# A change to a kernel

A Trainium2 kernel in raw Bass. Each change is traced through the code before it is run; then its result is given, and at the end why.

## The inputs

The reference program's inputs, by name, type and shape:

~~~text
x: float32 [4, 1024, 256]
ctx_1024: float32 [4, 77, 256]
mask_BxS_ff1: float32 [4, 1024]
mask_BxS2_ik0: int32 [4, 77]
L0_xattn_Ws: float32 [256, 256]
L0_xattn_W: float32 [256, 256]
L0_xattn_w: float32 [256, 1]
L0_xattn_b: float32 [1, 256]
L0_xattn_Wcw: float32 [1, 256]
L0_xattn_bcw: float32 [1]
L0_xattn_Wcb: float32 [1, 256]
L0_xattn_bcb: float32 [1]
L0_ffn_gate: float32 [256, 8]
L0_ffn_W1: float32 [8, 256, 1024]
L0_ffn_b1: float32 [8, 1024]
L0_ffn_W2: float32 [8, 1024, 256]
L0_ffn_b2: float32 [8, 256]
L0_ffn_Ws1: float32 [256, 1024]
L0_ffn_bs1: float32 [1024]
L0_ffn_Ws2: float32 [1024, 256]
L0_ffn_bs2: float32 [256]
~~~

## The kernel

This version passes the check below. Parts that the changes do not touch are left out, as marked.

~~~python
from contextlib import ExitStack
import concourse.bass as bass
from concourse import mybir
F32 = mybir.dt.float32
F32R = mybir.dt.float32r
BF16 = mybir.dt.bfloat16
I32 = mybir.dt.int32
U32 = mybir.dt.uint32
ALU = mybir.AluOpType
ACT = mybir.ActivationFunctionType
AX = mybir.AxisListType
P = 128
BANK = 512
EPS = 1e-5
NEG = 1e30
PAD = -3.0e38
CAP_FACTOR = 1.0
MIN_CAP = 8
RSQRT_MAGIC = 1597463007.0
FIRST_BIT = 29
BASE, TOP = 16512, 229344
EARLY_PAIR, LATE_SPLIT = 8, 8
FIRST_DIRECT = (4, 3, 3, 3, 2, 2, 2, 2)
AHEAD = 3
LAG = 2
LIST_FILL = (2, 3)
SPLIT_TERMS = ((1, 0), (0, 1), (0, 0))
ROUTE_PLACES = FIRST_BIT + 1 + 4
def tanh_blocks(B, UPB, C, T, G):
    rows = -(-T // G)
    blocks = []
    def block(units, k):
        pieces = [(r, G * k + r, c) for r in range(G) if G * k + r < T for c in range(C)]
        if len(units) == 1 or len(pieces) <= G:
            blocks.append((units, k, pieces))
        else:
            for c in range(C):
                blocks.append((units, k, [p for p in pieces if p[2] == c]))
    for bb in range(B):
        pair = tuple(range(bb * UPB, (bb + 1) * UPB))
        early = EARLY_PAIR if bb == 0 else 0
        late = LATE_SPLIT if bb == B - 1 else rows
        for k in range(early):
            block(pair[:1], k)
        for k in range(early, late):
            block(pair, k)
        for unit in pair[1:]:
            for k in range(early):
                block((unit,), k)
        for unit in pair:
            for k in range(late, rows):
                block((unit,), k)
    return blocks
def direct_pieces(n, units, pieces):
    if n < len(FIRST_DIRECT):
        return FIRST_DIRECT[n]
    if len(units) > 1:
        return 1 if n % 3 == 0 and len(pieces) > 2 else 0
    return 1
def work_order(blocks, B, UPB, C, M, J, E, XB, NH):
    UNITS = B * UPB
    LAST = len(blocks)
    va, vb = UNITS - 2, UNITS - 1
    passes = len(SPLIT_TERMS) * C
    order, slots = [], {}
    starts = [min(n for n in range(LAST) if UPB * bb in blocks[n][0]) for bb in range(B)]
    ends_at = {v: max(n for n in range(LAST) if v in blocks[n][0]) for v in range(UNITS)}
    def at_slots(base, places, stages):
        for place, steps in zip(places, stages, strict=True):
            slots.setdefault(base + place, []).extend(steps)
    def pre(v):
        return [[("x_stats", v)], [("x_guess", v), ("x_newton", v)], [("x_norm", v)], [("x_turn", v, c) for c in range(C)],
                [("x_turned", v, c) for c in range(C)], *[[("project", v, co)] for co in range(C)],
                *[[("feat", v, co)] for co in range(C)]]
    def tail(v):
        return [[("rho_out", v)], [("rho_turn", v)], [("att_shift", v)], [("att_exp", v)], [("weigh", v, 0)],
                [("weigh", v, 1), ("gate_in", v)], [("gates", v)], [("y_guess", v), ("y_newton", v)],
                [("y_norm", v), ("store_xn2", v)], [("y_turn", v, c) for c in range(C)],
                *[[("y_turned", v, c)] for c in range(C)], [("whole", v)], [("logits", v)],
                [("logits_out", v), ("logits_turn", v)], [("logits_shift", v)]]
    def probs_of(v):
        return [[("logits_exp", v)], [("router", v)]]
    def down_ends(v):
        steps = [("down_end", v, half) for half in range(2)]
        steps.append(("store_out", v))
        if v + XB < UNITS:
            steps.append(("load_x", v + XB))
        return steps
    first = pre(0)
    for steps in first[:2]:
# ... lines 91 to 95 left out
    for steps in first[2:5]:
        order.extend(steps)
    order += [("txt_bias", co) for co in range(C)]
    for steps in first[5:]:
# ... lines 100 to 106 left out
        before = starts[bb - 1]
# ... lines 108 to 119 left out
        begin, step = (starts[bb] + 15, 2.0) if bb + 1 < B else (starts[bb] + 14, 1.6)
# ... lines 121 to 126 left out
    def add(n):
        order.append(("add", n))
# ... lines 129 to 139 left out
    filler = [slots[n] for n in sorted(slots)]
    def fill(n=1):
        for _ in range(n):
            if filler:
                order.extend(filler.pop(0))
    def late_ffn(v):
        steps = []
        for m in range(M + 1):
            if m < M:
                steps.append([("up", v, m, 0, passes), ("gelu", v, m)])
            if m > 0:
                steps += [[("down", v, m - 1, 0, J // 2)], [("down", v, m - 1, J // 2, J)]]
        steps.append(down_ends(v))
        return steps
    filler += late_ffn(va) + late_ffn(vb)
    def split(ex):
        return [step for name in ("w1", "w2") for step in (("split_hi", name, ex), ("split_lo", name, ex))]
    end = tail(vb)
    end[7] = [("y_guess", vb), ("y_newton_last", vb)]
    order += [*end[0], *end[1], *end[2], ("att_exp", vb), ("logits_exp", va), *end[4], *end[5], *end[6], ("router", va), *end[7]]
    fill(5)
    for steps in (end[8], end[9]):
        order += steps
    fill(1)
    order += [*end[10], *end[11], *end[13]]
    fill(2)
    order += [("exp_again",), *end[12], *end[14], *end[15], ("logits_exp", vb)]
    fill(1)
    order += [("router", vb)]
    order += [("values",), ("load_expert", 0), *split(0), ("load_expert", 1)]
    for hf in range(NH):
        order += [("probs_turn", hf), ("probs_out", hf)]
    for bit in range(FIRST_BIT, -1, -1):
        order += [("count", bit), ("total", bit)]
        fill()
        order.append(("decide", bit))
    order += [("above",), ("total_above",)]
    fill()
    order.append(("left",))
    for name in ("equal", "chosen"):
        order += [("ranks", name), ("rank_total", name)]
        fill()
        order.append(("ranked", name))
    order.append(("slots_turn",))
    fill()
    order.append(("slots",))
    for ex in range(2):
        order.append(("mark", ex))
        fill(LIST_FILL[ex])
        for q in range(4):
            order += [("mark_slots", ex, q), ("list", ex, q)]
        order += [("listed", ex), ("fold", ex), ("folded", ex), ("gather", ex)]
    order.append(("load_b2",))
    def turn_gathered(ex):
        return [step for c in range(C) for step in (("g_turn", ex, c), ("g_hi", ex, c), ("g_lo", ex, c))]
    def up(ex, m):
        return [("e_up", ex, m), ("e_gelu", ex, m), ("e_hi", ex, m), ("e_lo", ex, m)]
# ... lines 197 to 201 left out
    for ex in range(E):
# ... lines 203 to 223 left out
def xattn_moe_kernel(nc, x, ctx_rows, ctx_mask, Ws, W, w, b, Wcw, bcw, Wcb, bcb,
                     gate, W1, b1, W2, b2, Ws1, bs1, Ws2, bs2, out, xn2_dram):
    B, S, D = x.shape
    T = ctx_rows.shape[1]
    E, _, H = W1.shape
    C = D // P
    M = H // P
    TOK = BANK
    J = TOK // P
    UPB = S // TOK
    UNITS = B * UPB
    NTOK = B * S
    NT = NTOK // P
    CAP = max(MIN_CAP, int(CAP_FACTOR * NTOK / E))
    A = CAP // P
    G = 4
    I = -(-T // G)
    R = G * I
    ZB, XB, UR = 4, 6, 4
    WIDTH = UPB * TOK
    JT = P // E
    NH = NT // JT
    HC = 4
    NL = 3
    assert D % P == 0 and CAP == TOK and I <= 32 and NT % JT == 0 and NH == 2 and UNITS % 2 == 0 and P % E == 0
    with ExitStack() as ctx:
        cursor = [BASE]
        def sb(name, shape, dt=F32, at=None):
            n = 1
            for k in shape[1:]:
                n *= k
            where = cursor[0] if at is None else at
            if at is None:
                cursor[0] += -(-n * (2 if dt == BF16 else 4) // 32) * 32
            return nc.alloc_sbuf_tensor_at(name, shape, dt, offset=where)
# ... lines 259 to 266 left out
        ident = sb("ident", [P, P])
        ones = sb("ones", [P, P])
        same_expert = sb("same_expert", [P, P])
        earlier_tile = sb("earlier_tile", [P, P])
# ... lines 271 to 277 left out
        NV = M * E + M + 4 * C
# ... lines 279 to 289 left out
        sm = sb("sm", [P, 2, 8, J])
        wb = sb("wb", [P, 2, 2, J])
        lg = sb("lg", [P, UNITS, J, E])
        lg_t = sb("lg_t", [P, 2, P])
        spare = sb("spare", [P, 2])
        probs = sb("probs", [P, NT, E])
        pt = sb("pt", [P, NH * P])
        eq = sb("eq", [P, NH * P])
        gt = sb("gt", [P, NH * P])
        scan = sb("scan", [P, NH * P])
        cur = sb("cur", [P, 4], I32)
        okbit = sb("okbit", [P, 2], I32)
        cnt = sb("cnt", [P, 8])
        off = sb("off", [P, NH])
        picked = sb("picked", [P, P])
        idx = sb("idx", [P, NL, A], I32)
        score = sb("score", [P, NL, A])
        first = cursor[0]
        z = sb("z", [P, ZB, G * C * TOK])
        feat = sb("feat", [P, 2, C, WIDTH])
        xn1 = sb("xn1", [P, J, D])
        xn2 = sb("xn2", [P, 2, J, D])
        tr_x = sb("tr_x", [P, C, TOK])
# ... lines 313 to 333 left out
        V = 5
# ... lines 335 to 362 left out
        banks = [ctx.enter_context(nc.psum_tensor(f"bank{i}", [P, BANK], F32)) for i in range(8)]
        RHO, UP, DOWN, MISC = (0, 1), (2, 3), (4, 5), (6, 7)
        va, vb = UNITS - 2, UNITS - 1
        LIST, SLOTS = MISC
        TOTAL = RHO[0]
        tot_ps = banks[TOTAL]
        SUM = {0: (4, 5), 1: (0, 1)}
# ... lines 370 to 372 left out
        LAST = len(blocks)
        batch_end = [max(n for n in range(LAST) if blocks[n][0][0] // UPB == bb) for bb in range(B)]
        unit_end = [max(n for n in range(LAST) if v in blocks[n][0]) for v in range(UNITS)]
        order = work_order(blocks, B, UPB, C, M, J, E, XB, NH)
        EMPTIES = {
            "vec_out": lambda: UP[0], "txt_t": lambda c: DOWN[c], "txt_bias": lambda co: UP[co],
            "wide_out": lambda i: DOWN[i], "x_turned": lambda v, c: MISC[c], "feat": lambda v, co: MISC[co],
            "rho_out": lambda v: RHO[v % 2], "att_shift": lambda v: MISC[0], "y_turned": lambda v, c: MISC[c],
            "logits_out": lambda v: MISC[0], "logits_shift": lambda v: MISC[1], "gelu": lambda v, m: UP[m % 2],
            "down_end": lambda v, half: DOWN[half], "probs_out": lambda hf: MISC[hf], "decide": lambda bit: TOTAL,
            "left": lambda: TOTAL, "ranked": lambda name: TOTAL, "slots": lambda: MISC[0], "listed": lambda ex: LIST,
            "folded": lambda ex: SLOTS, "g_lo": lambda ex, c: MISC[c], "e_gelu": lambda ex, m: UP[m % 2],
        }
        BY_DMA = ("load_x", "load_expert", "load_b2", "store_xn2", "store_out", "gather", "scatter")
        count, at = {}, {}
        for step in order:
            kind, args = step[0], step[1:]
            if kind in BY_DMA:
                continue
            name = f"bank{EMPTIES[kind](*args)}_empty" if kind in EMPTIES else kind
# ... lines 393 to 396 left out
        done_sem = {name: ctx.enter_context(nc.semaphore(name)) for name in count}
        final = {step[:3]: step for step in order if step[0] in ("up", "down")}
        def done(*step):
            name, n = at[step]
            return done_sem[name], n
        def signal(*step):
            return done_sem[at[step][0]]
        def semaphore(name):
            return ctx.enter_context(nc.semaphore(name))
        bank_empty = [done_sem[f"bank{i}_empty"] for i in range(8)]
        loaded = {name: semaphore(f"ld_{name}") for name in
# ... lines 408 to 410 left out
        xn2_stored = [semaphore(f"xn2_stored{v}") for v in range(UNITS)]
        stored = [semaphore(f"stored{v}") for v in range(UNITS)]
        gathered = [semaphore(f"gathered{k}") for k in range(2)]
        scattered = semaphore("scattered")
        consts = semaphore("consts")
        CONSTS = 11
        vector_link, pool_link = semaphore("vector_link"), semaphore("pool_link")
# ... lines 418 to 424 left out
        for name, src in vec_sources:
# ... lines 426 to 428 left out
        def x_rows(v):
            return x[v // UPB, (v % UPB) * TOK:(v % UPB + 1) * TOK, :].rearrange("(j p) d -> p j d", p=P)
        def bias_of(units, t, c):
            return txt_bias[:, c, units[0] // UPB * T + t:units[0] // UPB * T + t + 1]
        def feat_of(units, c):
            first = units[0] % UPB * TOK
            return feat[:, units[0] // UPB % 2, c, first:first + len(units) * TOK]
        block = ctx.enter_context(nc.Block())
        @block.sync
        def _(e):
# ... lines 439 to 442 left out
            for name, src in vec_sources:
                e.dma_start(vec_rows[col[name]:col[name] + src.shape[0], :], src).then_inc(loaded[name], 16)
            e.dma_start(mask_i, ctx_mask.rearrange("b t -> (b t)").partition_broadcast(P)).then_inc(loaded["mask"], 16)
            e.dma_start(bc[:, 0:1], bcw.partition_broadcast(P)).then_inc(loaded["bcw"], 16)
# ... lines 447 to 454 left out
            for step in order:
# ... lines 456 to 461 left out
                elif kind == "store_out":
                    v, = args
                    rows = out[v // UPB, (v % UPB) * TOK:(v % UPB + 1) * TOK, :]
                    e.wait_ge(*done("down_end", v, 0))
                    e.wait_ge(*done("down_end", v, 1))
                    e.dma_start(rows.rearrange("(j p) d -> p j d", p=P), x_ring[:, v % XB]).then_inc(stored[v], 16)
                elif kind == "load_x":
# ... lines 469 to 471 left out
                elif kind == "load_expert":
                    ex, = args
                    if ex == 0:
                        e.wait_ge(*done("router", vb))
                        e.wait_ge(*done("tanh", LAST - 1))
                        e.wait_ge(*done("rho", LAST - 1))
                        e.wait_ge(*done("y_turned", vb, C - 1))
                        e.wait_ge(xn2_stored[vb], 16)
                    else:
                        e.wait_ge(*done("split_lo", "w1", ex - 1))
# ... lines 482 to 490 left out
        def _(e):
            used = [0] * 8
            sums, begun = {}, set()
            left = {(v, r): sum(p[0] == r for units, _, pieces in blocks if v in units for p in pieces)
                    for v in range(UNITS) for r in range(G)}
            def take(bank):
                if used[bank]:
                    e.wait_ge(bank_empty[bank], used[bank])
                used[bank] += 1
                return banks[bank]
            def turn_four(dst, src, c):
                for j in range(J):
                    ins = e.transpose(dst[:, j * P:(j + 1) * P], src[:, j, c * P:(c + 1) * P], ident[:])
                return ins
            for step in order:
# ... lines 506 to 530 left out
                elif kind == "x_turn":
                    v, c = args
                    e.wait_ge(*done("x_norm", v))
                    turn_four(take(MISC[c]), xn1, c).then_inc(signal(*step), 1)
                elif kind == "project":
                    v, co = args
# ... lines 537 to 578 left out
                elif kind == "y_turn":
                    v, c = args
                    e.wait_ge(*done("y_norm", v))
                    turn_four(take(MISC[c]), xn2[:, v % 2], c).then_inc(signal(*step), 1)
                elif kind == "logits":
                    v, = args
# ... lines 585 to 596 left out
                elif kind == "logits_turn":
                    v, = args
                    e.wait_ge(*done("logits_out", v))
                    e.transpose(take(MISC[1])[:, 0:P], lg_t[:, v % 2], ident[:]).then_inc(signal(*step), 1)
                elif kind == "up":
                    v, m, first, end = args
# ... lines 603 to 619 left out
                        dst = take(DOWN[half]) if m == 0 and j % 2 == 0 else banks[DOWN[half]]
                        ins = e.matmul(dst[:, j % 2 * D:(j % 2 + 1) * D], u[:, m % UR, j * P:(j + 1) * P], ws2_sb[:, m, :],
                                       start=m == 0 and j % 2 == 0, stop=m == M - 1, skip_group_check=True)
                    ins.then_inc(signal(*step), 1)
                elif kind == "probs_turn":
                    hf, = args
                    e.wait_ge(*done("router", vb))
                    e.transpose(take(MISC[hf])[:, 0:P], probs[:, hf * JT:(hf + 1) * JT, :].rearrange("p t e -> p (t e)"),
                                ident[:]).then_inc(signal(*step), 1)
                elif kind in ("total", "total_above"):
                    if kind == "total":
                        e.wait_ge(*done("count", *args))
                    else:
                        e.wait_ge(*done("above"))
                    e.matmul(take(TOTAL)[:, 0:1], same_expert[:], cnt[:, 0:1], start=True, stop=True).then_inc(signal(*step), 1)
                elif kind == "rank_total":
                    e.wait_ge(*done("ranks", *args))
                    e.wait_ge(*done("earlier"))
                    dst = take(TOTAL)
                    e.matmul(dst[:, 0:1], earlier_tile[:], cnt[:, 2:3], start=True, stop=True)
                    e.matmul(dst[:, 1:2], same_expert[:], cnt[:, 2:3], start=True, stop=False)
                    e.matmul(dst[:, 1:2], earlier_tile[:], cnt[:, 3:4], start=False, stop=True).then_inc(signal(*step), 1)
                elif kind == "slots_turn":
                    e.wait_ge(*done("ranked", "chosen"))
                    dst = take(MISC[0])
                    for hf in range(NH):
                        ins = e.transpose(dst[:, hf * P:(hf + 1) * P], scan[:, hf * P:(hf + 1) * P], ident[:])
                    ins.then_inc(signal(*step), 1)
                elif kind == "list":
                    ex, q = args
                    e.wait_ge(*done("mark", ex))
                    e.wait_ge(*done("mark_slots", ex, q))
                    dst = take(LIST) if q == 0 else banks[LIST]
                    for tile in range(q * NT // 4, (q + 1) * NT // 4):
                        g = tile % G
                        ins = e.matmul(dst[32 * g:32 * g + 32, 0:P], pick[:, tile, :], onehot[:, tile, :],
                                       start=tile < G, stop=tile >= NT - G)
                    ins.then_inc(signal(*step), 1)
                elif kind == "fold":
                    ex, = args
                    e.wait_ge(*done("listed", ex))
                    e.matmul(take(SLOTS)[:, 0:V * A], picked[:], fold[:, 0:V * A], start=True,
                             stop=True).then_inc(signal(*step), 1)
                elif kind == "g_turn":
                    ex, c = args
                    e.wait_ge(gathered[ex % 2], 16 * A * (ex // 2 + 1))
                    turn_four(take(MISC[c]), xg[:, ex % 2], c).then_inc(signal(*step), 1)
                elif kind == "e_up":
                    ex, m = args
# ... lines 669 to 694 left out
        def _(e):
            for step in order:
                kind, args = step[0], step[1:]
                if kind == "tanh":
# ... lines 699 to 714 left out
                    e.wait_ge(*done("add", n))
                    e.activation(part, part, ACT.Tanh).then_inc(signal(*step), 1)
                elif kind == "att_exp":
                    v, = args
# ... lines 719 to 742 left out
                elif kind == "split_hi":
# ... lines 744 to 746 left out
                    if ex == 1:
                        e.wait_ge(*done(*final["up", vb, M - 1]))
                        e.wait_ge(*done(*final["down", vb, M - 1]))
                        e.wait_ge(stored[va], 16)
                        e.wait_ge(stored[vb], 16)
                    elif ex > 1:
                        e.wait_ge(*done("e_down", ex - 2, M - 1))
                    e.activation(parts[:, 0], raw[:], ACT.Copy).then_inc(signal(*step), 1)
                elif kind == "g_hi":
                    ex, c = args
                    e.wait_ge(*done("g_turn", ex, c))
                    if ex < 2:
                        e.wait_ge(*done(*final["up", va, M - 1]))
                        e.wait_ge(*done(*final["up", vb, M - 1]))
                        e.wait_ge(*done("logits", vb))
                    else:
                        e.wait_ge(*done("e_up", ex - 2, M - 1))
                    e.activation(xg_s[:, ex % 2, 0, c, :], banks[MISC[c]][:], ACT.Copy).then_inc(signal(*step), 1)
                elif kind == "e_gelu":
                    ex, m = args
# ... lines 767 to 780 left out
        def _(e):
            linked = 0
            def link(ins):
                nonlocal linked
                linked += 1
                ins.then_inc(pool_link, 1)
            e.memset(ident[:], 0.0).then_inc(consts, 1)
            e.wait_ge(consts, 1)
            e.affine_select(out=ident[:], in_=ident[:], compare_op=ALU.not_equal, fill=1.0, base=0, pattern=[[-1, P]],
                            channel_multiplier=1).then_inc(consts, 1)
            e.memset(ones[:], 1.0).then_inc(consts, 1)
            e.memset(spare[:], 0.0).then_inc(consts, 1)
# ... lines 793 to 795 left out
            e.iota(iota_slot[:], [[1, P]], base=0, channel_multiplier=0,
                   allow_small_or_imprecise_dtypes=True).then_inc(consts, 1)
            e.iota(iota_a[:], [[1, A]], base=0, channel_multiplier=0,
                   allow_small_or_imprecise_dtypes=True).then_inc(consts, 1)
            e.iota(tok_part[:], [[0, 2]], base=0, channel_multiplier=1,
                   allow_small_or_imprecise_dtypes=True).then_inc(consts, 1)
            e.iota(tok_tile[:], [[1, NT]], base=0, channel_multiplier=0,
                   allow_small_or_imprecise_dtypes=True).then_inc(consts, 1)
            for step in order:
                kind, args = step[0], step[1:]
                if kind in ("x_newton", "y_newton"):
# ... lines 807 to 824 left out
                            link(ins)
                        else:
                            ins.then_inc(signal(*step), 1)
                    if kind == "y_newton":
                        e.wait_ge(pool_link, linked)
                        e.tensor_tensor(ry, ry, scale[:, v % 2], ALU.mult).then_inc(signal(*step), 1)
                elif kind == "earlier":
                    e.wait_ge(*done("router_consts"))
                    e.affine_select(out=earlier_tile[:], in_=same_expert[:], compare_op=ALU.is_gt, fill=0.0, base=0,
                                    pattern=[[1, P]], channel_multiplier=-1).then_inc(signal(*step), 1)
                elif kind == "values":
                    e.wait_ge(*done("router", vb))
                    e.wait_ge(*done("tanh", LAST - 1))
                    e.wait_ge(*done("rho", LAST - 1))
                    e.wait_ge(*done("y_turned", vb, C - 1))
                    e.wait_ge(xn2_stored[vb], 16)
                    e.memset(pick[:], 0.0)
                    e.wait_ge(consts, CONSTS)
                    e.tensor_copy(vals[:, :, :, 0], tok_tile[:].unsqueeze(2).broadcast_to([P, NT, E]))
# ... lines 844 to 858 left out
                elif kind == "gather":
# ... lines 860 to 868 left out
                    for a in range(A):
                        where = bass.IndirectOffsetOnAxis(idx[:, ex % NL, a:a + 1].bitcast(U32), 0)
                        e.indirect_dma_start(xg[:, ex % 2, a, :], None, xn2_dram[:, :], where).then_inc(gathered[ex % 2], 16)
                elif kind == "scatter":
                    ex, = args
# ... lines 874 to 885 left out
        def _(e):
            linked = 0
            def link(ins):
                nonlocal linked
                linked += 1
                ins.then_inc(vector_link, 1)
            def normalise(src, dst, mean, factor):
                for j in range(J):
                    ins = e.tensor_scalar(dst[:, j, :], src[:, j, :], mean[:, j:j + 1], factor[:, j:j + 1], ALU.subtract, ALU.mult)
                return ins
            def rsqrt_guess(ry, ve):
                link(e.tensor_scalar(ry.bitcast(I32), ve.bitcast(I32), 1, None, ALU.logical_shift_right))
                e.wait_ge(vector_link, linked)
                return e.tensor_scalar(ry.bitcast(I32), ry.bitcast(I32), -1.0, RSQRT_MAGIC, ALU.mult, ALU.add)
            for step in order:
# ... lines 901 to 934 left out
                elif kind == "x_turned":
                    v, c = args
                    e.wait_ge(*done("x_turn", v, c))
                    if v > 0:
                        e.wait_ge(*done("project", v - 1, C - 1))
                    e.tensor_copy(tr_x[:, c, :], banks[MISC[c]][:]).then_inc(signal(*step), 1)
                elif kind == "txt_bias":
                    co, = args
                    e.wait_ge(*done("ctx_project", co))
                    e.wait_ge(*done("vec_out"))
                    e.tensor_scalar(txt_bias[:, co, :], banks[UP[co]][:, 0:B * T],
                                    vec[:, col["b"] + co:col["b"] + co + 1], None, ALU.add).then_inc(signal(*step), 1)
                elif kind == "feat":
                    v, co = args
# ... lines 949 to 1048 left out
                elif kind == "gate_in":
# ... lines 1050 to 1056 left out
                    e.wait_ge(vector_link, linked)
                    e.tensor_tensor(g, g, bc[:].unsqueeze(2).broadcast_to([P, 2, J]), ALU.add).then_inc(signal(*step), 1)
                elif kind == "y_guess":
                    v, = args
# ... lines 1061 to 1078 left out
                elif kind == "y_newton_last":
# ... lines 1080 to 1082 left out
                    for i in range(3):
# ... lines 1084 to 1090 left out
                        e.wait_ge(vector_link, linked)
                    e.tensor_tensor(ry, ry, scale[:, v % 2], ALU.mult).then_inc(signal(*step), 1)
                elif kind == "y_norm":
                    v, = args
                    e.wait_ge(*done("y_newton" if v < vb else "y_newton_last", v))
                    if v > 1:
                        e.wait_ge(*done("y_turn", v - 2, C - 1))
# ... lines 1098 to 1109 left out
                elif kind == "y_turned":
# ... lines 1111 to 1117 left out
                    e.wait_ge(vector_link, linked)
                    e.tensor_tensor(tr[:, v % 2, 1, c, :], src[:], hi.bitcast(F32), ALU.subtract).then_inc(signal(*step), 1)
                elif kind == "logits_out":
                    v, = args
                    e.wait_ge(*done("logits", v))
                    if v > 1:
                        e.wait_ge(*done("logits_turn", v - 2))
                    e.tensor_copy(lg_t[:, v % 2], banks[MISC[0]][:, 0:P]).then_inc(signal(*step), 1)
                elif kind == "logits_shift":
                    v, = args
# ... lines 1128 to 1134 left out
                elif kind == "router":
                    v, = args
                    total, inverse = sm[:, v % 2, 4, :], sm[:, v % 2, 5, :]
                    e.wait_ge(*done("logits_exp", v))
                    link(e.tensor_reduce(total, lg[:, v], AX.X, ALU.add))
                    e.wait_ge(vector_link, linked)
                    link(e.reciprocal(inverse, total))
                    e.wait_ge(vector_link, linked)
                    e.tensor_tensor(probs[:, v * J:(v + 1) * J, :], lg[:, v], inverse.unsqueeze(2).broadcast_to([P, J, E]),
                                    ALU.mult).then_inc(signal(*step), 1)
                elif kind == "down_end":
                    v, half = args
# ... lines 1147 to 1150 left out
                        ins = e.scalar_tensor_tensor(out=xs, in0=banks[DOWN[half]][:, j % 2 * D:(j % 2 + 1) * D],
                                                     scalar=shift[:, v, j:j + 1], in1=xs, op0=ALU.add, op1=ALU.add)
                    ins.then_inc(signal(*step), 1)
                elif kind == "probs_out":
                    hf, = args
                    e.wait_ge(*done("probs_turn", hf))
                    e.tensor_copy(pt[:, hf * P:(hf + 1) * P], banks[MISC[hf]][:, 0:P]).then_inc(signal(*step), 1)
                elif kind == "count":
                    bit, = args
                    if bit == FIRST_BIT:
                        e.memset(cur[:, 0:1], 0)
                        link(e.memset(cur[:, 1:2], 1 << FIRST_BIT))
                        e.wait_ge(*done("probs_out", 0))
                        e.wait_ge(*done("probs_out", NH - 1))
                        candidate = linked
                    e.wait_ge(vector_link, candidate)
                    e.tensor_scalar(gt[:], pt[:], cur[:, 1:2].bitcast(F32), None, ALU.is_ge, ALU.add,
                                    accum_out=cnt[:, 0:1]).then_inc(signal(*step), 1)
                elif kind == "decide":
                    bit, = args
                    e.wait_ge(*done("total", bit))
                    e.tensor_scalar(okbit[:, 0:1], tot_ps[:, 0:1], float(CAP), float(1 << bit),
                                    ALU.is_ge, ALU.mult).then_inc(signal(*step), 1)
                    e.wait_ge(*done("decide", bit))
                    if bit:
                        link(e.scalar_tensor_tensor(out=cur[:, 1:2], in0=okbit[:, 0:1], scalar=1 << (bit - 1),
                                                    in1=cur[:, 0:1], op0=ALU.bitwise_or, op1=ALU.bitwise_or))
                        candidate = linked
                    ins = e.tensor_tensor(cur[:, 0:1], okbit[:, 0:1], cur[:, 0:1], ALU.bitwise_or)
                    link(ins)
                elif kind == "above":
                    e.wait_ge(vector_link, linked)
                    e.tensor_scalar(gt[:], pt[:], cur[:, 0:1].bitcast(F32), None, ALU.is_gt, ALU.add,
                                    accum_out=cnt[:, 0:1]).then_inc(signal(*step), 1)
                elif kind == "left":
                    e.wait_ge(*done("total_above"))
                    link(e.tensor_scalar(eq[:], pt[:], cur[:, 0:1].bitcast(F32), None, ALU.is_equal))
                    e.tensor_scalar(cnt[:, 1:2], tot_ps[:, 0:1], -1.0, float(CAP), ALU.mult,
                                    ALU.add).then_inc(signal(*step), 1)
                elif kind == "ranks":
                    name, = args
                    src = eq if name == "equal" else gt
                    e.wait_ge(vector_link, linked)
                    if name == "chosen":
                        e.wait_ge(*done("ranked", "equal"))
                    for hf in range(NH):
                        part = slice(hf * P, (hf + 1) * P)
                        ins = e.tensor_tensor_scan(scan[:, part], src[:, part], src[:, part], 0.0, ALU.add, ALU.bypass)
                    link(ins)
                    e.wait_ge(vector_link, linked)
                    e.tensor_copy(cnt[:, 2:2 + NH], scan[:].rearrange("p (h k) -> p h k",
                                                                      h=NH)[:, :, P - 1]).then_inc(signal(*step), 1)
                elif kind == "ranked":
                    name, = args
                    e.wait_ge(*done("rank_total", name))
                    link(e.tensor_copy(off[:], tot_ps[:, 0:NH]))
                    e.wait_ge(vector_link, linked)
                    if name == "equal":
                        e.wait_ge(*done("left"))
                        for hf in range(NH):
                            part = slice(hf * P, (hf + 1) * P)
                            ins = e.tensor_scalar(scan[:, part], scan[:, part], off[:, hf:hf + 1], cnt[:, 1:2], ALU.add, ALU.is_le)
                        link(ins)
                        e.wait_ge(vector_link, linked)
                        link(e.tensor_tensor(eq[:], eq[:], scan[:], ALU.mult))
                        e.wait_ge(vector_link, linked)
                        ins = e.tensor_tensor(gt[:], gt[:], eq[:], ALU.add)
                        ins.then_inc(signal(*step), 1)
                    else:
                        for hf in range(NH):
                            part = slice(hf * P, (hf + 1) * P)
                            ins = e.scalar_tensor_tensor(out=scan[:, part], in0=scan[:, part], scalar=off[:, hf:hf + 1],
                                                         in1=gt[:, part], op0=ALU.add, op1=ALU.mult)
                        ins.then_inc(signal(*step), 1)
                elif kind == "slots":
                    e.wait_ge(*done("slots_turn"))
                    e.wait_ge(*done("tanh", LAST - 1))
                    e.wait_ge(*done("rho", LAST - 1))
                    e.wait_ge(xn2_stored[vb], 16)
                    e.tensor_scalar(slot_i[:], banks[MISC[0]][:, 0:NT * E], -1.0, None, ALU.add).then_inc(signal(*step), 1)
                    e.wait_ge(*done("slots"))
                    link(e.tensor_scalar(eq[:].bitcast(I32), slot_i[:], P - 1, None, ALU.bitwise_and))
                    link(e.tensor_scalar(gt[:].bitcast(I32), slot_i[:], P.bit_length() - 1, None, ALU.arith_shift_right))
# ... lines 1234 to 1237 left out
                elif kind == "mark":
# ... lines 1239 to 1246 left out
                    e.tensor_tensor(pick[:, :, 0:V * A].rearrange("p t (v a) -> p t v a", v=V),
                                    in_tile[:].unsqueeze(2).broadcast_to([P, NT, V, A]),
                                    vals[:, :, ex, :].unsqueeze(3).broadcast_to([P, NT, V, A]),
                                    ALU.mult).then_inc(signal(*step), 1)
                elif kind == "mark_slots":
                    ex, q = args
# ... lines 1253 to 1255 left out
                    e.tensor_tensor(onehot[:, tiles, :], slot_c[:, tiles, ex:ex + 1].broadcast_to([P, NT // 4, P]),
                                    iota_slot_h[:].unsqueeze(1).broadcast_to([P, NT // 4, P]),
                                    ALU.is_equal).then_inc(signal(*step), 1)
                elif kind == "listed":
                    ex, = args
                    e.wait_ge(*done("list", ex, 3))
                    if ex > 0:
                        e.wait_ge(*done("fold", ex - 1))
                    e.tensor_copy(picked[:], banks[LIST][:, 0:P]).then_inc(signal(*step), 1)
                elif kind == "folded":
                    ex, = args
# ... lines 1267 to 1289 left out
                elif kind == "e_out":
# ... lines 1291 to 1297 left out
                    for a in range(A):
                        bank = SUM[k][a // 2]
                        ins = e.tensor_tensor(y[:, k, a, :], banks[bank][:, a % 2 * D:(a % 2 + 1) * D], b2_rep[:, ex, :], ALU.add)
                        if a % 2 == 1:
                            ins.then_inc(bank_empty[bank], 1)
                            e.wait_ge(bank_empty[bank], count[f"bank{bank}_empty"] + ex // 2 + 1)
                        else:
                            link(ins)
                            e.wait_ge(vector_link, linked)
                        e.tensor_scalar(y[:, k, a, :], y[:, k, a, :], score[:, ex % NL, a:a + 1], None,
                                        ALU.mult).then_inc(signal(*step), 1)
_INS = ['x', 'ctx_1024', 'mask_BxS2_ik0', 'L0_xattn_Ws', 'L0_xattn_W', 'L0_xattn_w', 'L0_xattn_b', 'L0_xattn_Wcw',
        'L0_xattn_bcw', 'L0_xattn_Wcb', 'L0_xattn_bcb', 'L0_ffn_gate', 'L0_ffn_W1', 'L0_ffn_b1', 'L0_ffn_W2',
        'L0_ffn_b2', 'L0_ffn_Ws1', 'L0_ffn_bs1', 'L0_ffn_Ws2', 'L0_ffn_bs2']
def kernel(**inputs):
# ... lines 1313 to 1317 left out
    arrays, args = {}, []
    for name in _INS:
        a = _np.ascontiguousarray(inputs[name])
        arrays[f"in_{name}_dram"] = a
        args.append(nc.dram_tensor(f"in_{name}_dram", a.shape, _mybir.dt.from_np(a.dtype), kind="ExternalInput").ap())
    shape = tuple(inputs['x'].shape)
    out = nc.dram_tensor("out_0_dram", shape, _mybir.dt.float32, kind="ExternalOutput").ap()
    xn2 = nc.dram_tensor("xn2_dram", (shape[0] * shape[1], shape[2]), _mybir.dt.float32, kind="Internal").ap()
# ... lines 1326 to 1329 left out
~~~

## The check

Each version is built for the chip and then run in the instruction-level simulator with its race detector on. The run must end, and the outputs must be finite and agree with the reference within bounds. A version can fail by a data race, a semaphore race, a deadlock, NaN or inf, wrong values, a read of memory that it has not written, or a refusal by the build. The simulator fills memory that was never written with NaN and refuses most reads of bytes that still belong to an earlier tile. The race detector takes semaphore waits and drains, with what follows from them, as order. Queue order serves between TensorE's matmuls and transposes, except in the row-tile case below; on another engine it does not order a compute instruction's write after an earlier compute instruction's read, whatever the distance. It also counts as data races, when nothing orders them, two engines on one PSUM bank and 32-partition quadrant, reads included; two matmuls from different row tiles of one tiling mode into one bank and quadrant; and two Pool instructions in which different Q7 cores both read or both write the same 16 partitions, the cores being counted from each operand's start partition. A wait on an engine's compute instruction covers its earlier compute instructions. Most reads of SBUF or PSUM bytes last written under another tensor's name are refused, padding included.

## Change 1, to the kernel above

~~~diff
--- before.py
+++ after.py
@@ -17,15 +17,15 @@
 CAP_FACTOR = 1.0
 MIN_CAP = 8
 RSQRT_MAGIC = 1597463007.0
-FIRST_BIT = 29
+THRESHOLD_BITS, DIGIT = 30, 2
 BASE, TOP = 16512, 229344
 EARLY_PAIR, LATE_SPLIT = 8, 8
 FIRST_DIRECT = (4, 3, 3, 3, 2, 2, 2, 2)
 AHEAD = 3
 LAG = 2
+BY_VECTOR = ("down_end", "store_out", "load_x")
 LIST_FILL = (2, 3)
 SPLIT_TERMS = ((1, 0), (0, 1), (0, 0))
-ROUTE_PLACES = FIRST_BIT + 1 + 4
 def tanh_blocks(B, UPB, C, T, G):
     rows = -(-T // G)
     blocks = []
@@ -156,30 +156,31 @@
         return [step for name in ("w1", "w2") for step in (("split_hi", name, ex), ("split_lo", name, ex))]
     end = tail(vb)
     end[7] = [("y_guess", vb), ("y_newton_last", vb)]
-    order += [*end[0], *end[1], *end[2], ("att_exp", vb), ("logits_exp", va), *end[4], *end[5], *end[6], ("router", va), *end[7]]
-    fill(5)
-    for steps in (end[8], end[9]):
-        order += steps
+    ended = []
+    def fill_chain(n):
+        for _ in range(n):
+            steps = filler.pop(0)
+            ended.extend(step for step in steps if step[0] in BY_VECTOR)
+            order.extend(step for step in steps if step[0] not in BY_VECTOR)
+    order += [*end[0], *end[1], *end[2], ("att_exp", vb), ("logits_exp", va)]
+    fill_chain(1)
+    order += [*end[4], *end[5], *end[6], *end[7]]
+    fill_chain(3)
+    order += [("exp_again",), *end[8], *end[9], *ended]
     fill(1)
-    order += [*end[10], *end[11], *end[13]]
-    fill(2)
-    order += [("exp_again",), *end[12], *end[14], *end[15], ("logits_exp", vb)]
+    order += [*end[10], *end[11], *end[13], *end[12], ("router", va)]
     fill(1)
-    order += [("router", vb)]
+    order += [*end[14], *end[15], ("logits_exp", vb), ("router", vb)]
     order += [("values",), ("load_expert", 0), *split(0), ("load_expert", 1)]
     for hf in range(NH):
         order += [("probs_turn", hf), ("probs_out", hf)]
-    for bit in range(FIRST_BIT, -1, -1):
+    for bit in range(THRESHOLD_BITS - DIGIT, -1, -DIGIT):
         order += [("count", bit), ("total", bit)]
-        fill()
+        fill(2)
         order.append(("decide", bit))
-    order += [("above",), ("total_above",)]
-    fill()
-    order.append(("left",))
-    for name in ("equal", "chosen"):
-        order += [("ranks", name), ("rank_total", name)]
-        fill()
-        order.append(("ranked", name))
+    order += [("masks",), ("ranks",), ("rank_total",)]
+    fill(2)
+    order += [("offsets",), ("ranked",)]
     order.append(("slots_turn",))
     fill()
     order.append(("slots",))
@@ -245,6 +246,7 @@
     NH = NT // JT
     HC = 4
     NL = 3
+    CANDIDATES = (1 << DIGIT) - 1
     assert D % P == 0 and CAP == TOK and I <= 32 and NT % JT == 0 and NH == 2 and UNITS % 2 == 0 and P % E == 0
     with ExitStack() as ctx:
         cursor = [BASE]
@@ -296,11 +298,15 @@
         pt = sb("pt", [P, NH * P])
         eq = sb("eq", [P, NH * P])
         gt = sb("gt", [P, NH * P])
-        scan = sb("scan", [P, NH * P])
-        cur = sb("cur", [P, 4], I32)
-        okbit = sb("okbit", [P, 2], I32)
-        cnt = sb("cnt", [P, 8])
-        off = sb("off", [P, NH])
+        scan = sb("scan", [P, 2, NH * P])
+        cur = sb("cur", [P, 1], I32)
+        digit = sb("digit", [P, 1], I32)
+        reached = sb("reached", [P, CANDIDATES], I32)
+        candidate = sb("candidate", [P, CANDIDATES], I32)
+        steps_of = sb("steps_of", [P, THRESHOLD_BITS // DIGIT, CANDIDATES], I32)
+        turns_of = sb("turns_of", [P, THRESHOLD_BITS // DIGIT, CANDIDATES], I32)
+        cnt = sb("cnt", [P, CANDIDATES])
+        off = sb("off", [P, 4])
         picked = sb("picked", [P, P])
         idx = sb("idx", [P, NL, A], I32)
         score = sb("score", [P, NL, A])
@@ -380,7 +386,7 @@
             "rho_out": lambda v: RHO[v % 2], "att_shift": lambda v: MISC[0], "y_turned": lambda v, c: MISC[c],
             "logits_out": lambda v: MISC[0], "logits_shift": lambda v: MISC[1], "gelu": lambda v, m: UP[m % 2],
             "down_end": lambda v, half: DOWN[half], "probs_out": lambda hf: MISC[hf], "decide": lambda bit: TOTAL,
-            "left": lambda: TOTAL, "ranked": lambda name: TOTAL, "slots": lambda: MISC[0], "listed": lambda ex: LIST,
+            "offsets": lambda: TOTAL, "slots": lambda: MISC[0], "listed": lambda ex: LIST,
             "folded": lambda ex: SLOTS, "g_lo": lambda ex, c: MISC[c], "e_gelu": lambda ex, m: UP[m % 2],
         }
         BY_DMA = ("load_x", "load_expert", "load_b2", "store_xn2", "store_out", "gather", "scatter")
@@ -626,24 +632,21 @@
                     e.wait_ge(*done("router", vb))
                     e.transpose(take(MISC[hf])[:, 0:P], probs[:, hf * JT:(hf + 1) * JT, :].rearrange("p t e -> p (t e)"),
                                 ident[:]).then_inc(signal(*step), 1)
-                elif kind in ("total", "total_above"):
-                    if kind == "total":
-                        e.wait_ge(*done("count", *args))
-                    else:
-                        e.wait_ge(*done("above"))
-                    e.matmul(take(TOTAL)[:, 0:1], same_expert[:], cnt[:, 0:1], start=True, stop=True).then_inc(signal(*step), 1)
+                elif kind == "total":
+                    bit, = args
+                    e.wait_ge(*done("count", bit))
+                    e.matmul(take(TOTAL)[:, 0:CANDIDATES], same_expert[:], cnt[:], start=True, stop=True).then_inc(signal(*step), 1)
                 elif kind == "rank_total":
-                    e.wait_ge(*done("ranks", *args))
+                    e.wait_ge(*done("ranks"))
                     e.wait_ge(*done("earlier"))
                     dst = take(TOTAL)
-                    e.matmul(dst[:, 0:1], earlier_tile[:], cnt[:, 2:3], start=True, stop=True)
-                    e.matmul(dst[:, 1:2], same_expert[:], cnt[:, 2:3], start=True, stop=False)
-                    e.matmul(dst[:, 1:2], earlier_tile[:], cnt[:, 3:4], start=False, stop=True).then_inc(signal(*step), 1)
+                    e.matmul(dst[:, 0:2], earlier_tile[:], scan[:, :, NH * P - 1], start=True, stop=True)
+                    e.matmul(dst[:, 2:3], same_expert[:], scan[:, 0, NH * P - 1:NH * P], start=True, stop=True).then_inc(signal(*step), 1)
                 elif kind == "slots_turn":
-                    e.wait_ge(*done("ranked", "chosen"))
+                    e.wait_ge(*done("ranked"))
                     dst = take(MISC[0])
                     for hf in range(NH):
-                        ins = e.transpose(dst[:, hf * P:(hf + 1) * P], scan[:, hf * P:(hf + 1) * P], ident[:])
+                        ins = e.transpose(dst[:, hf * P:(hf + 1) * P], scan[:, 0, hf * P:(hf + 1) * P], ident[:])
                     ins.then_inc(signal(*step), 1)
                 elif kind == "list":
                     ex, q = args
@@ -831,7 +834,13 @@
                 elif kind == "earlier":
                     e.wait_ge(*done("router_consts"))
                     e.affine_select(out=earlier_tile[:], in_=same_expert[:], compare_op=ALU.is_gt, fill=0.0, base=0,
-                                    pattern=[[1, P]], channel_multiplier=-1).then_inc(signal(*step), 1)
+                                    pattern=[[1, P]], channel_multiplier=-1)
+                    e.memset(cur[:], 0)
+                    for place in range(THRESHOLD_BITS // DIGIT):
+                        for i in range(CANDIDATES):
+                            e.memset(steps_of[:, place, i:i + 1], (i + 1) << (place * DIGIT))
+                            ins = e.memset(turns_of[:, place, i:i + 1], (i + 1 ^ i) << (place * DIGIT))
+                    ins.then_inc(signal(*step), 1)
                 elif kind == "values":
                     e.wait_ge(*done("router", vb))
                     e.wait_ge(*done("tanh", LAST - 1))
@@ -1157,71 +1166,50 @@
                     e.tensor_copy(pt[:, hf * P:(hf + 1) * P], banks[MISC[hf]][:, 0:P]).then_inc(signal(*step), 1)
                 elif kind == "count":
                     bit, = args
-                    if bit == FIRST_BIT:
-                        e.memset(cur[:, 0:1], 0)
-                        link(e.memset(cur[:, 1:2], 1 << FIRST_BIT))
+                    if bit == THRESHOLD_BITS - DIGIT:
                         e.wait_ge(*done("probs_out", 0))
                         e.wait_ge(*done("probs_out", NH - 1))
-                        candidate = linked
-                    e.wait_ge(vector_link, candidate)
-                    e.tensor_scalar(gt[:], pt[:], cur[:, 1:2].bitcast(F32), None, ALU.is_ge, ALU.add,
-                                    accum_out=cnt[:, 0:1]).then_inc(signal(*step), 1)
+                        e.wait_ge(*done("earlier"))
+                        link(e.tensor_copy(candidate[:], steps_of[:, bit // DIGIT, :]))
+                    e.wait_ge(vector_link, linked)
+                    for i, passed in enumerate((gt[:], eq[:], scan[:, 0, :])):
+                        ins = e.tensor_scalar(passed, pt[:], candidate[:, i:i + 1].bitcast(F32), None, ALU.is_ge, ALU.add,
+                                              accum_out=cnt[:, i:i + 1])
+                    ins.then_inc(signal(*step), 1)
                 elif kind == "decide":
                     bit, = args
                     e.wait_ge(*done("total", bit))
-                    e.tensor_scalar(okbit[:, 0:1], tot_ps[:, 0:1], float(CAP), float(1 << bit),
-                                    ALU.is_ge, ALU.mult).then_inc(signal(*step), 1)
+                    e.scalar_tensor_tensor(out=reached[:], in0=tot_ps[:, 0:CANDIDATES], scalar=float(CAP),
+                                           in1=turns_of[:, bit // DIGIT, :], op0=ALU.is_ge, op1=ALU.mult).then_inc(signal(*step), 1)
                     e.wait_ge(*done("decide", bit))
+                    e.tensor_tensor(digit[:], reached[:, 0:1], reached[:, 1:2], ALU.bitwise_xor)
+                    link(e.tensor_tensor(cur[:], reached[:, 2:3], cur[:], ALU.bitwise_xor))
+                    e.wait_ge(vector_link, linked)
+                    link(e.tensor_tensor(cur[:], digit[:], cur[:], ALU.bitwise_xor))
+                    e.wait_ge(vector_link, linked)
                     if bit:
-                        link(e.scalar_tensor_tensor(out=cur[:, 1:2], in0=okbit[:, 0:1], scalar=1 << (bit - 1),
-                                                    in1=cur[:, 0:1], op0=ALU.bitwise_or, op1=ALU.bitwise_or))
-                        candidate = linked
-                    ins = e.tensor_tensor(cur[:, 0:1], okbit[:, 0:1], cur[:, 0:1], ALU.bitwise_or)
-                    link(ins)
-                elif kind == "above":
-                    e.wait_ge(vector_link, linked)
-                    e.tensor_scalar(gt[:], pt[:], cur[:, 0:1].bitcast(F32), None, ALU.is_gt, ALU.add,
-                                    accum_out=cnt[:, 0:1]).then_inc(signal(*step), 1)
-                elif kind == "left":
-                    e.wait_ge(*done("total_above"))
+                        link(e.tensor_tensor(candidate[:], steps_of[:, bit // DIGIT - 1, :], cur[:].broadcast_to([P, CANDIDATES]),
+                                             ALU.bitwise_or))
+                elif kind == "masks":
+                    e.tensor_scalar(gt[:], pt[:], cur[:, 0:1].bitcast(F32), None, ALU.is_gt)
                     link(e.tensor_scalar(eq[:], pt[:], cur[:, 0:1].bitcast(F32), None, ALU.is_equal))
-                    e.tensor_scalar(cnt[:, 1:2], tot_ps[:, 0:1], -1.0, float(CAP), ALU.mult,
-                                    ALU.add).then_inc(signal(*step), 1)
                 elif kind == "ranks":
-                    name, = args
-                    src = eq if name == "equal" else gt
-                    e.wait_ge(vector_link, linked)
-                    if name == "chosen":
-                        e.wait_ge(*done("ranked", "equal"))
-                    for hf in range(NH):
-                        part = slice(hf * P, (hf + 1) * P)
-                        ins = e.tensor_tensor_scan(scan[:, part], src[:, part], src[:, part], 0.0, ALU.add, ALU.bypass)
-                    link(ins)
-                    e.wait_ge(vector_link, linked)
-                    e.tensor_copy(cnt[:, 2:2 + NH], scan[:].rearrange("p (h k) -> p h k",
-                                                                      h=NH)[:, :, P - 1]).then_inc(signal(*step), 1)
+                    e.wait_ge(vector_link, linked)
+                    e.tensor_tensor_scan(scan[:, 0, :], gt[:], gt[:], 0.0, ALU.add, ALU.bypass)
+                    e.tensor_tensor_scan(scan[:, 1, :], eq[:], eq[:], 0.0, ALU.add, ALU.bypass).then_inc(signal(*step), 1)
+                elif kind == "offsets":
+                    e.wait_ge(*done("rank_total"))
+                    e.tensor_copy(off[:, 0:3], tot_ps[:, 0:3]).then_inc(signal(*step), 1)
                 elif kind == "ranked":
-                    name, = args
-                    e.wait_ge(*done("rank_total", name))
-                    link(e.tensor_copy(off[:], tot_ps[:, 0:NH]))
-                    e.wait_ge(vector_link, linked)
-                    if name == "equal":
-                        e.wait_ge(*done("left"))
-                        for hf in range(NH):
-                            part = slice(hf * P, (hf + 1) * P)
-                            ins = e.tensor_scalar(scan[:, part], scan[:, part], off[:, hf:hf + 1], cnt[:, 1:2], ALU.add, ALU.is_le)
-                        link(ins)
-                        e.wait_ge(vector_link, linked)
-                        link(e.tensor_tensor(eq[:], eq[:], scan[:], ALU.mult))
-                        e.wait_ge(vector_link, linked)
-                        ins = e.tensor_tensor(gt[:], gt[:], eq[:], ALU.add)
-                        ins.then_inc(signal(*step), 1)
-                    else:
-                        for hf in range(NH):
-                            part = slice(hf * P, (hf + 1) * P)
-                            ins = e.scalar_tensor_tensor(out=scan[:, part], in0=scan[:, part], scalar=off[:, hf:hf + 1],
-                                                         in1=gt[:, part], op0=ALU.add, op1=ALU.mult)
-                        ins.then_inc(signal(*step), 1)
+                    e.wait_ge(*done("offsets"))
+                    e.scalar_tensor_tensor(out=scan[:, 0, :], in0=scan[:, 0, :], scalar=off[:, 0:1], in1=gt[:],
+                                           op0=ALU.add, op1=ALU.mult)
+                    link(e.tensor_tensor(off[:, 3:4], off[:, 1:2], off[:, 2:3], ALU.add))
+                    e.wait_ge(vector_link, linked)
+                    link(e.scalar_tensor_tensor(out=scan[:, 1, :], in0=scan[:, 1, :], scalar=off[:, 3:4], in1=eq[:],
+                                                op0=ALU.add, op1=ALU.mult))
+                    e.wait_ge(vector_link, linked)
+                    e.tensor_tensor(scan[:, 0, :], scan[:, 0, :], scan[:, 1, :], ALU.add).then_inc(signal(*step), 1)
                 elif kind == "slots":
                     e.wait_ge(*done("slots_turn"))
                     e.wait_ge(*done("tanh", LAST - 1))
~~~

### Trace

1. The hunks, in order:
 - Constants: `FIRST_BIT`, `ROUTE_PLACES` go; `THRESHOLD_BITS, DIGIT = 30, 2` and `BY_VECTOR` come.
 - `work_order`: `fill_chain` holds back `down_end`, `store_out`, `load_x`; `router(va)` and `exp_again` move; the threshold loop has 15 trips with `fill(2)`; `masks`, `ranks`, `rank_total`, `offsets`, `ranked` replace the old end.
 - SBUF: `scan` doubles, `okbit` goes; `digit`, `reached`, `candidate`, `steps_of`, `turns_of` come; `cur`, `cnt`, `off` change shape.
 - `EMPTIES`: `offsets` replaces `left` and `ranked` on bank 0.
 - TensorE: `total`, `rank_total`, `slots_turn`. Pool: `earlier` gains memsets. VectorE: `count` to `ranked` rewritten.

2. Deferred steps. Suppose `fill_chain(3)` pops the `down_end` of an earlier unit and then the next unit's first `down`. TensorE executes `take(DOWN[half])` and waits on `bank4_empty`, whose increment is now in `ended`. Can that close a cycle? VectorE's steps before `ended` are `y_guess`, `y_newton_last`, `y_norm`. Among printed waits, `y_norm` needs `y_turn(v - 2)`, which is earlier on TensorE. The later `y_turn(vb)` is not needed by `y_norm(vb)`. So VectorE reaches `down_end`, and TensorE resumes. `store_out` waits for both `down_end` steps and stays behind them in `ended`. No cycle here.

3. The remaining filler moves. Before `end[10]` the old order popped 6 places, the new one 1+3+1 = 5. The lines of `y_turned` that may wait for an `up` of `vb - 2`, and the slots left over at this point, are left out. If the last such `up` sat at place 6, `logits(vb)` would precede it on TensorE and block. The printed lines do not show that; it remains a risk. Total pops are 6+30+2+1+5 = 44 against 9+30+4+5 = 48; what consumes a remainder is also left out.

4. Moved router. `router(va)` waits `done("logits_exp", va)`, which precedes it in the order, and uses `sm[:, va % 2]` slots 4 and 5. The `vb` steps now before it use the other parity, since `vb = va + 1`. `lg[:, va]` is indexed by unit. `probs_turn` waits `done("router", vb)`; that VectorE instruction comes after `router(va)`, and a wait covers earlier ones. `end[13]` before `end[12]` keeps the old order of `logits` and `whole`.

5. Who writes the new tables? `earlier` on Pool memsets `cur` and, for 15 places and 3 candidates, `steps_of` and `turns_of`; the last `ins` signals. All operands start at partition 0, so each Q7 core writes only its own partitions, and the bytes differ. VectorE reads first in `count(28)`, after `e.wait_ge(*done("earlier"))`. The largest value, `3 << 28`, has a two-bit significand, so it would be exact even through an fp32 conversion. Python reads `i + 1 ^ i` as `(i+1)^i`: 1, 3, 1.

6. Trip bit 28: `candidate` is 1<<28, 2<<28, 3<<28; the wait on `linked` covers it. Three `tensor_scalar` instructions write `gt`, `eq`, `scan[:, 0]` and `cnt` 0, 1, 2; the third signals and covers the others. `total` multiplies `same_expert` with `cnt[:]`, giving three columns of bank 0. `decide` turns passed candidates into 1, 3, 1 shifted: none gives 0, one gives 1, two give 1^3 = 2, three give 1^3^1 = 3. Counts fall monotonically with the candidate, so no other combination occurs. The multiply has powers of two or three times one, exact in fp32; XOR is on int32 at both sides and is raw-bit.

7. Operand legality of `scalar_tensor_tensor`: one PSUM tensor (`tot_ps`) and one SBUF tensor, within the one-PSUM-input rule in the Trainium skill's PSUM page. Input dtypes are fp32 and int32; the skill's VectorE page says integers are converted for arithmetic. A builder check on the mixture cannot be excluded, but nothing printed suggests it. The output is int32 in SBUF.

8. Hazards across trips. `reached` is guarded by `wait_ge(*done("decide", bit))`. `digit` and the first `cur` XOR precede a link wait, which covers both; the second XOR has its own. `candidate` is rewritten after `total`, which waited for `count`, so its readers are finished. At the middle trip bit 14 the next `count(12)` waits `linked` before reading `candidate`; `cnt` was read by `total(14)`, already waited for in `decide(14)`. `cur` is next written after that same wait, so its read is finished. At bit 0 no candidate is written; `cur` has been waited for, and `masks` reads it safely.

9. Bank 0 count: 15 `total` takes plus one `rank_total`, emptied by 15 `decide` and one `offsets`. Every extra take has its increment. `e_out` uses `count[...]`, computed from the same order, so its base follows.

10. Ranks. `masks` links `eq`, whose completion covers `gt`; `ranks` waits. The two scans write disjoint halves of `scan` over 256 columns; the second signals. `rank_total` reads column 255 of both, `scan[:, :, NH * P - 1]`, a strided [P, 2] moving operand. The second `start=True` clears bits but not columns 0 and 1, and nothing accumulates later, as the zero-region rule in the Trainium skill's PSUM page states. `dst` holds earlier above-counts, earlier equal-counts and the total above.

11. Does scanning both halves as one run break the ranks? Partition (t, e) holds tiles t and JT+t, so the numbering is now t first, then half. `earlier_tile` adds whole partitions of lower t, including both halves. Ranks are still a permutation 1..n per expert; only the order of exact ties at the threshold differs. List order does not alter which row is gathered with which score.

12. Ties beyond CAP are no longer zeroed: rank 513 becomes slot 512, and the shift by 7 gives tile 4. `iota_a` spans 0..3, so an equality match would give nothing; the comparing lines in `mark` are left out. Rank 0 still becomes -1 and tile -1, as formerly.

13. `ranked`: it waits `offsets`, updates `scan[:, 0]` unlinked, then links `off[:, 3:4]`, a different column from `off[:, 0:1]`. The wait covers both. The second update is linked and waited, and the final add signals `ranked`. `slots_turn` waits for that. `slots` rewrites `eq` and `gt` only after `slots_turn`, past all their readers.

14. Space: `scan` adds 1024 bytes; the small buffers go from 4×32 = 128 to 6×32+2×192 = 576, adding 448. Growth is 1472 bytes; the total cannot be formed from the printed lines.

15. Weighing: no fault follows from printed lines. The riskiest new access is VectorE reading the Pool-written `steps_of` and `cur`, closed by `e.wait_ge(*done("earlier"))` in the first `count`. The remaining risks are the unseen filler length (deadlock) and space. The forecast is a pass.

Verdict before the run: it passes the check (chance of passing: 77 in 100).

### Result

The version passed the check.

## Why change 1 passed

A near version failed with a data race:

~~~text
RaceCondition: Single-core race (core 0)
WRITE(gt_89) without proper synchronization with prior op WRITE(gt_89) which is DVE instruction #1209, but this WRITE is only synchronized with DVE instructions through #1208.
Prior Instruction I-9020 : DVE TensorScalarPtr wait:S[vector_link]>=200 out=[dt.float32@gt_89_set:[[256, 128], [1, 256]], dt.float32@cnt_97_set:[[3, 128], [1, 1]]] in=[dt.float32@pt_87_set:[[256, 128], [1, 256]], dt.float32@candidate_94_set:[[3, 128], [1, 1]]] op0=AluOpType.is_ge reverse0=False op1=AluOpType.add reverse1=False apply_transpose=False is_tensor_scalar_addr=False is_scalar_tensor_tensor=False is_tensor_tensor_scan=False negate_second_output=False 
[cut]
~~~

From that version to this one:

~~~diff
--- before.py
+++ after.py
@@ -1173,6 +1173,6 @@
                         link(e.tensor_copy(candidate[:], steps_of[:, bit // DIGIT, :]))
                     e.wait_ge(vector_link, linked)
-                    for i in range(CANDIDATES):
-                        ins = e.tensor_scalar(gt[:], pt[:], candidate[:, i:i + 1].bitcast(F32), None, ALU.is_ge, ALU.add,
+                    for i, passed in enumerate((gt[:], eq[:], scan[:, 0, :])):
+                        ins = e.tensor_scalar(passed, pt[:], candidate[:, i:i + 1].bitcast(F32), None, ALU.is_ge, ALU.add,
                                               accum_out=cnt[:, i:i + 1])
                     ins.then_inc(signal(*step), 1)
~~~

The easiest place to break is the new `count` step, which issues three `tensor_scalar` instructions with no wait between them. Each writes a full [P, 256] mask besides its count. `enumerate((gt[:], eq[:], scan[:, 0, :]))` gives the three masks separate bytes, and `cnt[:, i:i + 1]` separates the counts.

The near version sent all three masks to `gt[:]`. Its message names WRITE(gt_89) against a prior WRITE(gt_89), DVE #1209, in a step synchronised only through #1208. The prior instruction is an `is_ge` with accumulator, so the pair is likely two neighbours of one trip. The rule comes from the message and the stated check: VectorE queue order does not order two writes. The VectorE skill page shows that a same-engine read after write is unsafe without a semaphore, but measures no write after write; the chip effect is not run.

Between trips the same masks are safe: `total` waits on the third instruction's signal, which covers the earlier two, and `decide` waits on `total` before the next `count`. The original kernel wrote `gt` once per trip behind that same chain. The final `masks` and scans overwrite these buffers only after the last `decide`.

The trace in hindsight. No single step decided it. Step 6 states the separate destinations and step 8 the order between trips, but neither asks what happens if the three writes share a buffer, and step 15 ranks the `steps_of` read as riskiest instead.

Step 11 is false: "only the order of exact ties at the threshold differs". Scanning both halves in one run and placing equals after above renumbers the chosen tokens generally; its point that list order is harmless stands.

Step 2 is incomplete: `fill_chain(1)` also precedes `gate_in`.

The pass settles, for the simulator, the filler doubt of step 3, the mixed dtypes of step 7, the overflow ties of step 12 as far as the inputs meet them, and the space of step 14. Steps 3, 12 and 14 rested on left-out lines, step 7 on a guess.

To carry over. When one VectorE instruction becomes several in a loop without waits, check every output of each, including a mask that is merely a by-product of an accumulator, for bytes shared with its neighbours.
